# A change to a kernel

A Trainium2 kernel in Tile. Each change is traced through the code before it is run; then its result is given, and at the end why.

## The reference

~~~python
import numpy as np
import jax
import jax.numpy as jnp
def _softmax(x, axis=-1):
    return jax.nn.softmax(x, axis=axis)
def _gelu(x):
    return jax.nn.gelu(x, approximate=True)
def _silu(x):
    return jax.nn.silu(x)
def _sigmoid(x):
    return jax.nn.sigmoid(x)
def _layernorm(x, axis=-1, eps=1e-05):
    m = jnp.mean(x, axis=axis, keepdims=True)
    v = jnp.var(x, axis=axis, keepdims=True)
    return (x - m) / jnp.sqrt(v + eps)
def _scatter_add(tgt, idx, src, axis=0):
    return tgt.at[idx].add(src)
def _segment_sum(src, seg, n):
    return jax.ops.segment_sum(src, seg, n)
kernel_name = 'mk_xattn_seq_d1_seqx_r2_03d48e'
def setup_inputs(seed: int=0):
    np.random.seed(seed)
    _w = jnp.asarray
    def _rec_inputs():
        import jax
        import jax.numpy as jnp
        _rk = jax.random.key(seed)
        x = 7.22e-05 + 1 * jax.random.normal(jax.random.fold_in(_rk, 1), (4, 1024, 1024), jnp.float32)
        _lenS = 1024 - jax.random.randint(jax.random.fold_in(_rk, 7), (4,), 0, max(1, 1024 // 4) + 1, jnp.int32)
        _lenS2 = 1601 - jax.random.randint(jax.random.fold_in(_rk, 8), (4,), 0, max(1, 1601 // 4) + 1, jnp.int32)
        _ctx_2048P = jax.random.normal(jax.random.fold_in(_rk, 11), (4, 16, 1024), jnp.float32)
        _ctx_2048c = jax.random.dirichlet(jax.random.fold_in(_rk, 511), 0.3 * jnp.ones((16,), jnp.float32), (4, 1601))
        _ctx_2048t = jnp.einsum('bsk,bkd->bsd', _ctx_2048c, _ctx_2048P)
        _ctx_2048t = _ctx_2048t * jax.lax.rsqrt(jnp.mean(jnp.square(_ctx_2048t)) + 1e-12) * 0.953939
        ctx_2048 = 4.13588e-05 + 0.999923 * (_ctx_2048t + 0.3 * jax.random.normal(jax.random.fold_in(_rk, 611), (4, 1601, 1024), jnp.float32))
        _validS = jnp.arange(1024)[None, :] < _lenS[:, None]
        _validS2 = jnp.arange(1601)[None, :] < _lenS2[:, None]
        _causal = jnp.tril(jnp.ones((1024, 1024), dtype=bool))
        mask_Bx1xSxS2_ff0 = jnp.where(jnp.ones((4, 1, 1024, 1601), dtype=bool), 0.0, -1000000000.0).astype(jnp.float32)
        return (x, ctx_2048, mask_Bx1xSxS2_ff0)
    x, ctx_2048, mask_Bx1xSxS2_ff0 = _rec_inputs()
    def _L0_xattn_setup():
        import jax, jax.numpy as jnp
        import numpy as np
        H = 1024
        NH = 32
        KVH = 8
        HD = H // NH
        GROUPS = NH // KVH
        EPS = 1e-06
        B, L, S = (4, 512, 512)
        def _gqa_forward(hidden_state, encoder_hidden_state, encoder_attention_mask, Wq, bq, Wk, bk, Wv, bv, Wo, bo, gamma, beta):
            b, l, _ = hidden_state.shape
            s = encoder_hidden_state.shape[1]
            q = hidden_state @ Wq + bq
            k = encoder_hidden_state @ Wk + bk
            v = encoder_hidden_state @ Wv + bv
            q = q.reshape(b, l, KVH, GROUPS, HD).transpose(0, 2, 3, 1, 4)
            k = k.reshape(b, s, KVH, HD).transpose(0, 2, 1, 3)
            v = v.reshape(b, s, KVH, HD).transpose(0, 2, 1, 3)
            scale = 1.0 / jnp.sqrt(jnp.asarray(HD, q.dtype))
            scores = jnp.einsum('bkgld,bksd->bkgls', q, k) * scale
            scores = scores + encoder_attention_mask[:, :, None, :, :]
            attn = jax.nn.softmax(scores, axis=-1)
            out = jnp.einsum('bkgls,bksd->bkgld', attn, v)
            out = out.transpose(0, 3, 1, 2, 4).reshape(b, l, H)
            out = out @ Wo + bo
            x = out + hidden_state
            mu = jnp.mean(x, axis=-1, keepdims=True)
            var = jnp.var(x, axis=-1, keepdims=True)
            return (x - mu) * jax.lax.rsqrt(var + EPS) * gamma + beta
        key = jax.random.key(seed)
        ks = jax.random.split(key, 12)
        sd = 0.02
        return {'hidden_state': jax.random.normal(ks[0], (B, L, H), jnp.float32), 'encoder_hidden_state': jax.random.normal(ks[1], (B, S, H), jnp.float32), 'encoder_attention_mask': jnp.zeros((B, 1, L, S), jnp.float32), 'Wq': jax.random.normal(ks[2], (H, H), jnp.float32) * sd, 'bq': jnp.zeros((H,), jnp.float32), 'Wk': jax.random.normal(ks[3], (H, KVH * HD), jnp.float32) * sd, 'bk': jnp.zeros((KVH * HD,), jnp.float32), 'Wv': jax.random.normal(ks[4], (H, KVH * HD), jnp.float32) * sd, 'bv': jnp.zeros((KVH * HD,), jnp.float32), 'Wo': jax.random.normal(ks[5], (H, H), jnp.float32) * sd, 'bo': jnp.zeros((H,), jnp.float32), 'gamma': jnp.ones((H,), jnp.float32), 'beta': jnp.zeros((H,), jnp.float32)}
    _L0_xattn_all = _L0_xattn_setup()
    _L0_xattn_in = {k: v for k, v in _L0_xattn_all.items() if k in ('Wq', 'bq', 'Wk', 'bk', 'Wv', 'bv', 'Wo', 'bo', 'gamma', 'beta')}
    del _L0_xattn_all
    return {'x': x, 'ctx_2048': ctx_2048, 'mask_Bx1xSxS2_ff0': mask_Bx1xSxS2_ff0, 'L0_xattn_Wq': _L0_xattn_in['Wq'], 'L0_xattn_bq': _L0_xattn_in['bq'], 'L0_xattn_Wk': _L0_xattn_in['Wk'], 'L0_xattn_bk': _L0_xattn_in['bk'], 'L0_xattn_Wv': _L0_xattn_in['Wv'], 'L0_xattn_bv': _L0_xattn_in['bv'], 'L0_xattn_Wo': _L0_xattn_in['Wo'], 'L0_xattn_bo': _L0_xattn_in['bo'], 'L0_xattn_gamma': _L0_xattn_in['gamma'], 'L0_xattn_beta': _L0_xattn_in['beta']}
def reference(x, ctx_2048, mask_Bx1xSxS2_ff0, L0_xattn_Wq, L0_xattn_bq, L0_xattn_Wk, L0_xattn_bk, L0_xattn_Wv, L0_xattn_bv, L0_xattn_Wo, L0_xattn_bo, L0_xattn_gamma, L0_xattn_beta):
    import jax
    import jax.numpy as jnp
    def _L0_xattn_ref(hidden_state, encoder_hidden_state, encoder_attention_mask, Wq, bq, Wk, bk, Wv, bv, Wo, bo, gamma, beta):
        import jax, jax.numpy as jnp
        import numpy as np
        H = 1024
        NH = 32
        KVH = 8
        HD = H // NH
        GROUPS = NH // KVH
        EPS = 1e-06
        B, L, S = (4, 512, 512)
        def _gqa_forward(hidden_state, encoder_hidden_state, encoder_attention_mask, Wq, bq, Wk, bk, Wv, bv, Wo, bo, gamma, beta):
            b, l, _ = hidden_state.shape
            s = encoder_hidden_state.shape[1]
            q = hidden_state @ Wq + bq
            k = encoder_hidden_state @ Wk + bk
            v = encoder_hidden_state @ Wv + bv
            q = q.reshape(b, l, KVH, GROUPS, HD).transpose(0, 2, 3, 1, 4)
            k = k.reshape(b, s, KVH, HD).transpose(0, 2, 1, 3)
            v = v.reshape(b, s, KVH, HD).transpose(0, 2, 1, 3)
            scale = 1.0 / jnp.sqrt(jnp.asarray(HD, q.dtype))
            scores = jnp.einsum('bkgld,bksd->bkgls', q, k) * scale
            scores = scores + encoder_attention_mask[:, :, None, :, :]
            attn = jax.nn.softmax(scores, axis=-1)
            out = jnp.einsum('bkgls,bksd->bkgld', attn, v)
            out = out.transpose(0, 3, 1, 2, 4).reshape(b, l, H)
            out = out @ Wo + bo
            x = out + hidden_state
            mu = jnp.mean(x, axis=-1, keepdims=True)
            var = jnp.var(x, axis=-1, keepdims=True)
            return (x - mu) * jax.lax.rsqrt(var + EPS) * gamma + beta
        return _gqa_forward(hidden_state, encoder_hidden_state, encoder_attention_mask, Wq, bq, Wk, bk, Wv, bv, Wo, bo, gamma, beta)
    x = _L0_xattn_ref(x, ctx_2048, mask_Bx1xSxS2_ff0, L0_xattn_Wq, L0_xattn_bq, L0_xattn_Wk, L0_xattn_bk, L0_xattn_Wv, L0_xattn_bv, L0_xattn_Wo, L0_xattn_bo, L0_xattn_gamma, L0_xattn_beta)
    return x
_drawn_inputs = setup_inputs
def setup_inputs(seed=0):
    import zlib
    import numpy as np
    out = dict(_drawn_inputs(seed))
    spreads = {'L0_xattn_bq': (0.0, 0.8),
     'L0_xattn_bk': (0.0, 2.0),
     'L0_xattn_bv': (0.0, 0.1),
     'L0_xattn_bo': (0.0, 0.1),
     'L0_xattn_gamma': (1.0, 0.2),
     'L0_xattn_beta': (0.0, 0.1)}
    factors = {}
    for name, (base, spread) in spreads.items():
        noise = np.random.default_rng([zlib.crc32(name.encode()), seed]).standard_normal(out[name].shape)
        drawn = base * np.exp(spread * noise) if base else spread * noise
        out[name] = jnp.asarray(drawn.astype(out[name].dtype))
    for name, factor in factors.items():
        out[name] = (out[name] * factor).astype(out[name].dtype)
    return out
~~~

## The kernel

This version passes the check below.

~~~python
import heapq
from contextlib import ExitStack
import concourse.bass as bass
import concourse.tile as tile
from concourse import mybir
from concourse.masks import make_identity
from concourse._compat import with_exitstack
FP = mybir.dt.float32
I32 = mybir.dt.int32
HP = mybir.dt.float16
AF = mybir.ActivationFunctionType
ALU = mybir.AluOpType
AX = mybir.AxisListType
PSUM = bass.MemoryType.PSUM
DRAM = bass.MemoryType.DRAM
P = 128
HD = 32
G = 4
EXP_SHIFT = 10.0
X_SCALE = 16.0
W_SCALE = 256.0
V_SCALE = 64.0
Q_SCALE = 0.5
EPS = 1e-6
RSQRT_SEED = 0x5F3759DF
PAIRS = ((0, 0), (1, 0), (0, 1))
CFG = dict(LAG=5, C=4, HI=(1100, 1100), LO=(1450, 1450), NZ=4, NHL=4, NT=3, NPT=5, TL=2, ZL=2, PB=(1, 3), GAP=2, PER=(1.3, 1.3, 1.3, 1.3), CAP=1.5, BA=0.2, FEED=0.9, QA=4, OB=6, NR=3, PH=1, PL=2)
@with_exitstack
def kernel_body(ctx: ExitStack, tc: tile.TileContext, x, xT, cT, mask,
                      Wq, bq, Wk, bk, Wv, bv, Wo, bo, gamma, beta, out):
    nc = tc.nc
    B, L, D = x.shape
    S = mask.shape[2]
    KVD = Wk.shape[1]
    KV = KVD // HD
    H = KV * G
    KC = D // P
    NC = -(-S // P)
    LT = L // P
    KB = KVD // P
    LASTK = S - (NC - 1) * P
    SA = 1024
    SB = S - SA
    LH = 512 if L % 512 == 0 else L
    K_SCALE = 1.0 / (Q_SCALE * HD ** 0.5)
    UNS = 1.0 / (X_SCALE * W_SCALE)
    NQ = D // 256
    pool = lambda name, bufs, **kw: ctx.enter_context(tc.tile_pool(name=name, bufs=bufs, **kw))
    const = pool("const", 1)
    dram = pool("dram", 1, space=DRAM)
    sb = pool("sb", 2)
    sm = pool("sm", 8)
    ps_s = pool("ps_s", 2, space=PSUM)
    ps_o = pool("ps_o", CFG["PB"][0], space=PSUM)
    ps_t = pool("ps_t", CFG["PB"][1], space=PSUM)
    qd = [[dram.tile([2, 2, P, L], HP, name=f"qd_{b}_{k}") for k in range(KV // 2)] for b in range(B)]
    kd = [[dram.tile([2, P, S], HP, name=f"kd_{b}_{k}") for k in range(KB)] for b in range(B)]
    vd = [dram.tile([P, NC, KV, 2 * HD], HP, name=f"vd_{b}") for b in range(B)]
    ad = [[dram.tile([P, 2, KC, P], HP, name=f"ad_{b}_{t}") for t in range(LT)] for b in range(B)]
    wqd = [dram.tile([P, 2, KC, 256], HP, name=f"wqd_{i}") for i in range(NQ)]
    wkd = dram.tile([P, 2, 2, KC, KVD], HP, name="wkd")
    ident = const.tile([P, P], FP, name="ident")
    make_identity(nc, ident)
    bq_s = const.tile([P, KV], FP, name="bq_s")
    nc.sync.dma_start(out=bq_s, in_=bq.rearrange("(k p) -> p k", p=P))
    nc.vector.tensor_scalar_mul(bq_s, bq_s, Q_SCALE)
    bk_s = const.tile([P, KB], FP, name="bk_s")
    nc.sync.dma_start(out=bk_s, in_=bk.rearrange("(k p) -> p k", p=P))
    nc.vector.tensor_scalar_mul(bk_s, bk_s, K_SCALE)
    def bcast(src, n, name):
        t = const.tile([P, n], FP, name=name)
        nc.sync.dma_start(out=t, in_=src.rearrange("(o n) -> o n", o=1).to_broadcast([P, n]))
        return t
    bv_s = bcast(bv, KVD, "bv_s")
    nc.vector.tensor_scalar_mul(bv_s, bv_s, V_SCALE)
    bgA = const.tile([P, KC * 1024], HP, name="bgA")
    bgB = const.tile([P, KC * 1024], HP, name="bgB")
    C = CFG["C"]
    DC = NC - C
    C0 = C * P
    hls = [const.tile([P, 2, DC * P], HP, name=f"hl{i}") for i in range(CFG["NHL"])]
    for t in hls:
        nc.gpsimd.memset(t[:, :, S - C0:], 0.0)
    bo_hl = const.tile([2, D], HP, name="bo_hl")
    ones = const.tile([2, P], HP, name="ones")
    nc.gpsimd.memset(ones, W_SCALE)
    def load_bo():
        f = sb.tile([P, S], FP, tag="z", name="raw", bufs=CFG["NZ"])[:1, :D]
        nc.sync.dma_start(out=f, in_=bo.rearrange("(o n) -> o n", o=1))
        t = sb.tile([P, 2 * DC, P], HP, tag="T", name="T", bufs=CFG["NT"])[:1, :KC].rearrange("p c n -> p (c n)")
        nc.vector.tensor_scalar(bo_hl[:1], f, V_SCALE, None, ALU.mult)
        nc.vector.scalar_tensor_tensor(t, f, V_SCALE, bo_hl[:1], ALU.mult, ALU.subtract)
        nc.sync.dma_start(out=bo_hl[1:2], in_=t)
    start = [True]
    mode = [0]
    END = "end"
    now = [0]
    seq = [0]
    queues = {"act": [], "pool": [], "dve": [], "sp": []}
    def later(q, d, fn):
        if start[0]:
            fn()
        else:
            heapq.heappush(queues[q], (now[0] + d, seq[0], fn))
            seq[0] += 1
    def flush(q):
        while queues[q] and queues[q][0][0] <= now[0]:
            heapq.heappop(queues[q])[2]()
    def drain():
        while any(queues.values()):
            q = min((q for q in queues.values() if q), key=lambda q: q[0][:2])
            heapq.heappop(q)[2]()
    def split(hi, lo, raw, scale, d0, d1, open_):
        def high():
            if start[0]:
                nc.scalar.activation(hi, raw, AF.Copy, scale=scale)
            else:
                nc.gpsimd.tensor_scalar(hi, raw, scale, 1.0, ALU.mult, ALU.mult)
        def low():
            if scale == 1.0:
                nc.vector.tensor_tensor(lo, raw, hi, ALU.subtract)
            else:
                nc.vector.scalar_tensor_tensor(lo, raw, scale, hi, ALU.mult, ALU.subtract)
            open_[0] -= 1
        later("pool", d0, high)
        later("dve", d1, low)
    def pieces(src, n0, n, hl, scale):
        k = 1
        while k < KC and 2 * k * n <= (1024 if start[0] else 512):
            k *= 2
        cs = range(0, KC, k)
        open_ = [len(cs)]
        return [(src, c, k, n0, n, hl, scale, open_) for c in cs]
    def wait(open_):
        while open_[0] > 0:
            yield END
    def feed(src, c, k, n0, n, hl, scale, open_):
        if start[0]:
            t = sb.tile([P, S], FP, tag="z", name="raw", bufs=CFG["NZ"])
        else:
            t = sb.tile([P, 512], FP, tag="raw", name="raw", bufs=CFG["NR"])
        t = t[:, :k * n].rearrange("p (c n) -> p c n", c=k)
        nc.sync.dma_start(out=t, in_=src[c * P:(c + k) * P, n0:n0 + n].rearrange("(c p) n -> p c n", p=P))
        split(hl[:, 0, c:c + k, :n], hl[:, 1, c:c + k, :n], t, scale, CFG["PH"], CFG["PL"], open_)
    def feed_all(ps):
        for p in ps:
            later("sp", 0, lambda p=p: feed(*p))
            yield CFG["FEED"]
        yield from wait(ps[0][-1])
    def bg_ps():
        return ps_t.tile([P, 512], FP, tag="t", name="ps")
    def fetch(pairs):
        open_ = [len(pairs)]
        def fn(dst, src):
            nc.sync.dma_start(out=dst, in_=src)
            open_[0] -= 1
        for d, (dst, src) in enumerate(pairs):
            later("sp", d, lambda dst=dst, src=src: fn(dst, src))
        return open_
    def mm3(ps, lhs, rhs, side=(), first=True):
        n = ps.shape[1]
        side = list(side)
        every = KC // len(side) if side else KC + 1
        for c in range(KC):
            if c % every == 0 and side:
                p = side.pop(0)
                later("sp", 0, lambda p=p: feed(*p))
            for i, (u, v) in enumerate(PAIRS):
                nc.tensor.matmul(ps, lhsT=lhs(u, c), rhs=rhs(v, c),
                                 start=first and c == 0 and i == 0, stop=c == KC - 1 and i == 2)
                if c < KC - 1 or i < 2:
                    yield n / 2400
    def hilo(ps, n, bias, scale, store):
        def evac():
            t = sb.tile([P, 512], FP, tag="pt", name="pt")
            nc.scalar.activation(t[:, :n], ps[:, :n], AF.Identity, bias=bias, scale=scale)
            rest(t)
        def rest(t):
            hl = []
            def high():
                hl.append(sb.tile([P, 2, 512], HP, tag="phl", name="phl"))
                if start[0]:
                    nc.scalar.copy(hl[0][:, 0, :n], t[:, :n])
                else:
                    nc.gpsimd.tensor_scalar(hl[0][:, 0, :n], t[:, :n], 1.0, 1.0, ALU.mult, ALU.mult)
            def low():
                nc.vector.tensor_tensor(hl[0][:, 1, :n], t[:, :n], hl[0][:, 0, :n], ALU.subtract)
            later("pool", 1, high)
            later("dve", 2, low)
            later("sp", 3, lambda: store(hl[0]))
        later("act", 0, evac)
    cs = bgA.rearrange("p (s t c n) -> p s t c n", s=2, t=2, c=KC)
    xs = bgA.rearrange("p (t c n) -> p t c n", t=2, c=KC)
    wq_sl = bgB.rearrange("p (s t c n) -> p s t c n", s=2, t=2, c=KC)
    wkv = bgB.rearrange("p (w t c n) -> p w t c n", w=2, t=2, c=KC)
    wo_h = [t.rearrange("p (t c n) -> p t c n", t=2, c=KC) for t in (bgA, bgB)]
    def v_out(ps, m, b, sc):
        def evac():
            v = sb.tile([P, 512], FP, tag="pt", name="pt")[:m, :KVD]
            nc.vector.scalar_tensor_tensor(v, ps[:m, :KVD], UNS * V_SCALE, bv_s[:m], ALU.mult, ALU.add)
            v3 = v.rearrange("p (k d) -> p k d", d=HD)
            hl = []
            def high():
                hl.append(sb.tile([P, KV, 2, HD], HP, tag="phl", name="vhl"))
                if start[0]:
                    nc.scalar.copy(hl[0][:m, :, 0], v3)
                else:
                    nc.gpsimd.tensor_scalar(hl[0][:m, :, 0], v3, 1.0, 1.0, ALU.mult, ALU.mult)
            def low():
                nc.vector.tensor_tensor(hl[0][:m, :, 1], v3, hl[0][:m, :, 0], ALU.subtract)
            later("pool", 1, high)
            later("dve", 2, low)
            later("sp", 3, lambda: nc.sync.dma_start(
                out=vd[b][:m, sc], in_=hl[0][:m].rearrange("p k t d -> p k (t d)")))
        later("dve", 0, evac)
    def bg_kv(b, first=False):
        mode[0] = 0
        if first:
            for wi, w in enumerate((Wk, Wv)):
                yield from feed_all(pieces(w, 0, KVD, wkv[:, wi], W_SCALE))
            nc.sync.dma_start(out=wkd, in_=wkv)
        else:
            got = fetch([(wkv[:, w], wkd[:, w]) for w in range(2)])
        chunks = [(ci, s0, min(256, S - s0)) for ci, s0 in enumerate(range(0, S, 256))]
        todo = [pieces(cT[b], s0, n, cs[:, ci % 2], X_SCALE) for ci, s0, n in chunks]
        yield from feed_all(todo[0])
        if not first:
            yield from wait(got)
        for ci, s0, n in chunks:
            hl = cs[:, ci % 2]
            yield from wait(todo[ci][0][-1])
            nxt = todo[ci + 1] if ci + 1 < len(chunks) else []
            for kb in range(KB):
                ps = bg_ps()
                ksl = slice(kb * P, (kb + 1) * P)
                side = nxt[kb * 2:kb * 2 + 2]
                yield from mm3(ps[:, :n], lambda u, c: wkv[:, 0, u, c, ksl], lambda v, c: hl[:, v, c, :n], side)
                def store(o, kb=kb, s0=s0, n=n):
                    for u in range(2):
                        nc.sync.dma_start(out=kd[b][kb][u, :, s0:s0 + n], in_=o[:, u, :n])
                hilo(ps, n, bk_s[:, kb:kb + 1], UNS * K_SCALE, store)
                yield END
            for s1 in range(0, n, P):
                m = min(P, n - s1)
                ps = bg_ps()
                yield from mm3(ps[:m, :KVD], lambda u, c: hl[:, u, c, s1:s1 + m], lambda v, c: wkv[:, 1, v, c])
                v_out(ps, m, b, (s0 + s1) // P)
                yield END
    def bg_q(b, l0, n, first=False):
        wis = range(NQ)
        def get_w(wi):
            w = wq_sl[:, wi % 2]
            return fetch([(w[:, :, c:c + 2], wqd[wi][:, :, c:c + 2]) for c in range(0, KC, 2)])
        def wpieces(wi):
            return pieces(Wq, wi * 256, 256, wq_sl[:, wi % 2], W_SCALE)
        def keep(wi):
            later("sp", 1, lambda: nc.sync.dma_start(out=wqd[wi], in_=wq_sl[:, wi % 2]))
        if first:
            yield from feed_all(wpieces(wis[0]))
            keep(wis[0])
            got = [0]
        else:
            got = get_w(wis[0])
        yield from feed_all(pieces(xT[b], l0, n, xs, X_SCALE))
        for wi in wis:
            w = wq_sl[:, wi % 2]
            yield from wait(got)
            if first and wi != wis[0]:
                keep(wi)
            nxt = []
            if wi != wis[-1]:
                if first:
                    nxt = wpieces(wi + 1)
                    got = nxt[0][-1]
                else:
                    got = get_w(wi + 1)
            for j in range(2):
                k = wi * 2 + j
                ps = bg_ps()
                yield from mm3(ps[:, :n], lambda u, c: w[:, u, c, j * P:(j + 1) * P],
                               lambda v, c: xs[:, v, c, :n], nxt[j * 2:j * 2 + 2])
                def store(o, k=k):
                    for u in range(2):
                        nc.sync.dma_start(out=qd[b][k // 2][u, k % 2, :, l0:l0 + n], in_=o[:, u, :n])
                hilo(ps, n, bq_s[:, k:k + 1], UNS * Q_SCALE, store)
                yield END
    def o_load(b, lt):
        at = sb.tile([P, 2, KC, P], HP, tag="atl", name="atl", bufs=2)
        nc.sync.dma_start(out=at, in_=ad[b][lt])
        return at
    def y_load(b, lt):
        y = sb.tile([P, D], FP, tag="y", name="y", bufs=2)
        nc.sync.dma_start(out=y, in_=x[b, lt * P:(lt + 1) * P, :])
        return y
    def bg_os(todo):
        todo = list(todo)
        got = {}
        def load(t):
            def fn():
                got[t] = o_load(*t)
            later("sp", 0, fn)
        asked = set()
        for i, t in enumerate(todo):
            if t not in asked:
                while t not in stored:
                    yield END
                load(t)
                asked.add(t)
                for _ in range(3):
                    yield END
            while t not in got:
                yield END
            mode[0] = 1
            while i > 1 and todo[i - 2] not in finished:
                yield END
            later("sp", 0, lambda t=t: got.__setitem__((t, "y"), y_load(*t)))
            while (t, "y") not in got:
                yield END
            at, y = got[t], got[t, "y"]
            st = sm.tile([P, 2, 6], FP, tag="bn", name="bn", bufs=2)
            for n in range(2):
                sl = slice(n * 512, (n + 1) * 512)
                if n == 1 and i + 1 < len(todo) and todo[i + 1] in stored:
                    load(todo[i + 1])
                    asked.add(todo[i + 1])
                ps = bg_ps()
                nc.tensor.matmul(ps, lhsT=ones, rhs=bo_hl[:, sl], start=True, stop=False)
                yield .22
                yield from mm3(ps, lambda u, c: at[:, u, c], lambda v, c: wo_h[n][:, v, c], (), False)
                def evac(ps=ps, sl=sl, y=y):
                    nc.vector.scalar_tensor_tensor(y[:, sl], ps, 1.0 / (W_SCALE * V_SCALE), y[:, sl],
                                                   ALU.mult, ALU.add)
                later("dve", 0, evac)
                later("dve", 1, lambda n=n, sl=sl, st=st, y=y: nc.vector.bn_stats(st[:, n], y[:, sl]))
                if n == 1:
                    norm(*t, y, st)
                yield END
    def norm(b, lt, y, st):
        mv = sm.tile([P, 8], FP, tag="mv", name="mv", bufs=2)
        mean, var, v, h, r, t = (mv[:, i:i + 1] for i in range(6))
        ops = [lambda: nc.vector.bn_aggr(mv[:, 0:2], st)]
        def scaled():
            nc.vector.tensor_scalar(v, var, EPS, None, ALU.add)
            nc.vector.tensor_scalar(h, var, EPS, -0.5, ALU.add, ALU.mult)
        ops.append(scaled)
        ops.append(lambda r=r, t=t: nc.vector.tensor_scalar(t.bitcast(I32), v.bitcast(I32), 1, None,
                                                   ALU.logical_shift_right))
        ops.append(lambda r=r, t=t: nc.vector.tensor_scalar(r.bitcast(I32), t.bitcast(I32), -1, RSQRT_SEED,
                                                   ALU.mult, ALU.add))
        for _ in range(3):
            ops.append(lambda r=r, t=t: nc.vector.tensor_scalar(t, r, r, h, ALU.mult, ALU.mult))
            ops.append(lambda r=r, t=t: nc.vector.tensor_scalar(t, t, 1.5, r, ALU.add, ALU.mult))
            r, t = t, r
        for n in range(2):
            sl = slice(n * 512, (n + 1) * 512)
            ops.append(lambda sl=sl: nc.vector.scalar_tensor_tensor(
                y[:, sl], y[:, sl], mean, ga_s[:, sl], ALU.subtract, ALU.mult))
            ops.append(lambda sl=sl, r=r: nc.vector.scalar_tensor_tensor(
                y[:, sl], y[:, sl], r, be_s[:, sl], ALU.mult, ALU.add))
        d = 2
        for i, op in enumerate(ops):
            later("dve", d, op)
            d += i % 2 if i < len(ops) - 5 else 1
        def store():
            nc.sync.dma_start(out=out[b, lt * P:(lt + 1) * P, :], in_=y)
            finished.add((b, lt))
        later("sp", d, store)
    tiles = [(b, lt, h) for b in range(B) for lt in range(LT) for h in range(H)]
    kst, vst, vft, mst, qst, ost, ast, grp, acc, sums = ({} for _ in range(10))
    W = {}
    stored, finished = set(), set()
    at_done = []
    def loads(i):
        b, lt, h = tiles[i]
        k, g = divmod(h, G)
        if lt == 0 and g == 0:
            kst[b, k] = sb.tile([3 * HD, S], HP, tag="k", name="k", bufs=8)
            kb, r = k // (P // HD), k % (P // HD) * HD
            for j, u in enumerate((0, 0, 1)):
                nc.sync.dma_start(out=kst[b, k][j * HD:(j + 1) * HD], in_=kd[b][kb][u, r:r + HD])
            if k % 2 == 0:
                t = vst[b, k // 2] = sb.tile([P, NC, 2, 2 * HD], HP, tag="v", name="v", bufs=4)
                nc.sync.dma_start(out=t[:, :NC - 1], in_=vd[b][:, :NC - 1, k:k + 2])
                nc.sync.dma_start(out=t[:LASTK, NC - 1], in_=vd[b][:LASTK, NC - 1, k:k + 2])
                f = vft[b, k // 2] = sb.tile([P, C, 2, HD], FP, tag="vf", name="vf", bufs=4)
                later("pool", 3, lambda: nc.gpsimd.tensor_tensor(
                    f, t[:, :C, :, :HD], t[:, :C, :, HD:], ALU.add))
        if h == 0:
            mst[b, lt] = sb.tile([P, S], FP, tag="m", name="m")
            nc.sync.dma_start(out=mst[b, lt], in_=mask[b, lt * P:(lt + 1) * P, :])
    def load_q(i):
        b, lt, h = tiles[i]
        k = h // G
        t = qst[b, lt, k // 2] = sb.tile([3 * HD, 2 * G, P], HP, tag="q", name="q", bufs=2)
        for j, u in enumerate((0, 1, 0)):
            src = qd[b][k // 2][u].rearrange("k (g d) l -> d (k g) l", d=HD)
            nc.sync.dma_start(out=t[j * HD:(j + 1) * HD], in_=src[:, :, lt * P:(lt + 1) * P])
    def scores(i, s0, s1):
        b, lt, h = tiles[i]
        k, g = divmod(h, G)
        q, ks = qst[b, lt, k // 2][:, k % 2 * G + g], kst[b, k]
        ps = ps_s.tile([P, SA], FP, tag="s", name="ps")
        for n0 in range(s0, s1, 512):
            n = min(512, s1 - n0)
            nc.tensor.matmul(ps[:, n0 - s0:n0 - s0 + n], lhsT=q, rhs=ks[:, n0:n0 + n], start=True, stop=True)
        W[i, s0] = ps
    def ttr(i):
        b, lt, h = tiles[i]
        k, g = divmod(h, G)
        m = mst[b, lt]
        if g == 0:
            grp[b, lt, k] = sm.tile([P, 3, G], FP, tag="st", name="st", bufs=4)
        st = grp[b, lt, k]
        z = W[i, "z"] = sb.tile([P, S], FP, tag="z", name="z", bufs=CFG["NZ"])
        mx = sm.tile([P, 2], FP, tag="mx", name="mx", bufs=4)
        nc.vector.tensor_tensor_reduce(out=z[:, :SA], in0=W.pop((i, 0)), in1=m[:, :SA], scale=1.0, scalar=-3e38,
                                       op0=ALU.add, op1=ALU.max, accum_out=mx[:, 0:1])
        nc.vector.tensor_tensor_reduce(out=z[:, SA:S], in0=W.pop((i, SA))[:, :SB], in1=m[:, SA:S], scale=1.0,
                                       scalar=mx[:, 0:1], op0=ALU.add, op1=ALU.max,
                                       accum_out=mx[:, 1:2])
        nc.vector.tensor_scalar(st[:, 0, g:g + 1], mx[:, 1:2], -1.0, EXP_SHIFT, ALU.mult, ALU.add)
    def exp_hi(i):
        b, lt, h = tiles[i]
        k, g = divmod(h, G)
        st, z, hl = grp[b, lt, k], W[i, "z"], hls[i % CFG["NHL"]]
        nc.scalar.activation(z, z, AF.Exp, bias=st[:, 0, g:g + 1], accum_out=st[:, 1, g:g + 1])
        e = W[i, "hi"] = CFG["HI"][mode[0]]
        W[i, "lo"] = CFG["LO"][mode[0]]
        nc.scalar.copy(hl[:, 0, :e - C0], z[:, C0:e])
    def pool_hi(i):
        e, z, hl = W[i, "hi"], W[i, "z"], hls[i % CFG["NHL"]]
        if e < S:
            nc.gpsimd.tensor_scalar(hl[:, 0, e - C0:S - C0], z[:, e:], 1.0, 1.0, ALU.mult, ALU.mult)
    def pool_lo(i):
        e, z, hl = W[i, "lo"], W[i, "z"], hls[i % CFG["NHL"]]
        nc.gpsimd.tensor_tensor(hl[:, 1, :e - C0], z[:, C0:e], hl[:, 0, :e - C0], ALU.subtract)
    def dve_lo(i):
        e, z, hl = W[i, "lo"], W[i, "z"], hls[i % CFG["NHL"]]
        if e < S:
            nc.vector.tensor_tensor(hl[:, 1, e - C0:S - C0], z[:, e:], hl[:, 0, e - C0:S - C0], ALU.subtract)
    def turn_hl(i):
        T = W[i, "T"] = sb.tile([P, 2 * DC, P], HP, tag="T", name="T", bufs=CFG["NT"])
        nc.sync.dma_start_transpose(T, hls[i % CFG["NHL"]].rearrange("p t s -> p (t s)"))
    def turn_z(i):
        z = W[i, "z"]
        tps = W[i, "tps"] = ps_t.tile([P, C, P], FP, tag="t", name="tps")
        for c in range(C):
            nc.tensor.transpose(tps[:, c], z[:, c * P:(c + 1) * P], ident)
    def keep_pt(i):
        pt = W[i, "pt"] = sb.tile([P, C, P], FP, tag="ptp", name="ptp", bufs=CFG["NPT"])
        nc.scalar.copy(pt, W.pop((i, "tps")))
    def av32(i):
        b, lt, h = tiles[i]
        k = h // G
        f = vft[b, k // 2]
        am = ps_t.tile([P, P], FP, tag="t", name="am")
        pts = [W.pop((i - G + 1 + j, "pt")) for j in range(G)]
        for c in range(C):
            for j in range(G):
                nc.tensor.matmul(am[j * HD:(j + 1) * HD], lhsT=f[:, c, k % 2], rhs=pts[j][:, c],
                                 start=c == 0, stop=c == C - 1)
        def fn():
            ams = sums[b, lt, k] = sm.tile([P, P], FP, tag="am", name="ams", bufs=2)
            nc.scalar.copy(ams, am)
        later("act", 0, fn)
    def av16(i):
        b, lt, h = tiles[i]
        k, g = divmod(h, G)
        T = W.pop((i, "T"))
        v = vst[b, k // 2][:, :, k % 2]
        if g == 0:
            acc[b, lt, k] = ps_o.tile([P, G, 3, HD], FP, tag="acc", name="acc")
        a = acc[b, lt, k]
        for p, n in ((0, 2), (1, 1)):
            for c in range(C, NC):
                kk = P if c < NC - 1 else LASTK
                nc.tensor.matmul(a[:, g, :n], lhsT=T[:kk, p * DC + c - C], rhs=v[:kk, c, :n * HD],
                                 start=p == 0 and c == C, stop=p == 1 and c == NC - 1)
        for key in ("z", "hi", "lo"):
            W.pop((i, key))
        if g < G - 1:
            return
        nc.tensor.matmul(a[:, :, 2], lhsT=sums.pop((b, lt, k)), rhs=ident.rearrange("p (g d) -> p g d", d=HD),
                         start=True, stop=True)
        st = grp.pop((b, lt, k))
        if k % 2 == 0:
            ost[b, lt] = sb.tile([P, 2, G, HD], FP, tag="o", name="o")
        o = ost[b, lt]
        t = sm.tile([P, G, HD], FP, tag="t", name="t", bufs=1)
        def fold():
            nc.vector.reciprocal(st[:, 2], st[:, 1])
            nc.vector.tensor_reduce(t, a.rearrange("p g t d -> p g d t"), AX.X, ALU.add)
        later("dve", 0, fold)
        later("pool", 0, lambda: nc.gpsimd.tensor_tensor(
            o[:, k % 2], t, st[:, 2].unsqueeze(2).to_broadcast([P, G, HD]), ALU.mult))
        if k % 2:
            at_done.append((i + 2, b, lt, k, o))
    def turn_o(b, lt, k, o):
        if k == 1:
            ast[b, lt] = sb.tile([P, 2, KC, P], HP, tag="at", name="at", bufs=1)
        at = ast[b, lt]
        tps = ps_t.tile([P, 2, P], FP, tag="t", name="tps")
        for j in range(2):
            nc.tensor.transpose(tps[:, j], o[:, j].rearrange("p g d -> p (g d)"), ident)
        ks = slice(k - 1, k + 1)
        later("act", 0, lambda: nc.scalar.copy(at[:, 0, ks], tps))
        later("dve", 1, lambda: nc.vector.tensor_tensor(at[:, 1, ks], tps, at[:, 0, ks], ALU.subtract))
        if k == KV - 1:
            def store():
                nc.sync.dma_start(out=ad[b][lt], in_=at)
                stored.add((b, lt))
            later("sp", 1, store)
    blocks = [(l0, LH) for l0 in range(0, L, LH)]
    def run(g):
        for _ in g:
            pass
    run(bg_q(0, 0, P, True))
    run(bg_kv(0, True))
    load_bo()
    ga_s = bcast(gamma, D, "ga_s")
    be_s = bcast(beta, D, "be_s")
    start[0] = False
    def background():
        for l0, n in [(P, LH - P)] + blocks[1:]:
            if n:
                yield from bg_q(0, l0, n)
            yield ("q", l0 + n)
        todo = [(b, lt) for b in range(B - 1) for lt in range(LT)]
        for b in range(1, B):
            if b == 2:
                ready, todo = todo[:CFG["OB"]], todo[CFG["OB"]:]
                yield from bg_wo()
                yield from bg_os(ready)
            yield from bg_kv(b)
            for l0, n in blocks:
                yield from bg_q(b, l0, n)
            yield ("b", b - 1)
        yield from bg_wo()
        yield from bg_os(todo + [(B - 1, lt) for lt in range(LT)])
        yield ("all",)
    def bg_wo():
        for i in range(2):
            yield from feed_all(pieces(Wo, i * 512, 512, wo_h[i], W_SCALE))
    bg = background()
    seen = {("q", P)}
    credit = [0.0]
    hold = [0]
    def spend(limit, slot):
        used = 0.0
        if 2 * now[0] + slot < hold[0]:
            return
        while credit[0] > 0 and used < limit:
            u = next(bg, END)
            if u is END:
                hold[0] = 2 * now[0] + slot + CFG["GAP"]
                break
            if isinstance(u, tuple):
                seen.add(u)
                continue
            credit[0] -= u
            used += u
    def until(tag):
        while tag not in seen:
            u = next(bg)
            if isinstance(u, tuple):
                seen.add(u)
            drain()
        drain()
    prev = {}
    instructions = nc.cur_bb.bb.instructions
    mark = [len(instructions)]
    def chain():
        for ins in instructions[mark[0]:]:
            if ins.engine in prev:
                tc.add_manual_dep(ins, prev[ins.engine], mybir.DependencyInfo(
                    mybir.DependencyClass.NoSync, mybir.DependencyReason.DATA), reason="order")
            prev[ins.engine] = ins.name
        mark[0] = len(instructions)
    n = len(tiles)
    LAG, AHEAD, TL, ZL = CFG["LAG"], 8, CFG["TL"], CFG["ZL"]
    have = lambda i: 0 <= i < n
    i = -AHEAD
    while i < n + LAG + 6 or ("all",) not in seen or any(queues.values()):
        now[0] = i
        j = i + AHEAD
        if have(i):
            credit[0] = min(credit[0] + CFG["PER"][tiles[i][0]], CFG["CAP"])
        elif i >= n:
            credit[0] = 100.0
        if have(i):
            scores(i, 0, SA)
        if i >= 0:
            spend(CFG["BA"], 0)
        if have(i):
            scores(i, SA, S)
        if have(i - ZL):
            turn_z(i - ZL)
        if have(i - LAG):
            av16(i - LAG)
        if have(i - ZL - 1) and tiles[i - ZL - 1][2] % G == G - 1:
            av32(i - ZL - 1)
            credit[0] -= 1.2
        if at_done and at_done[0][0] <= i - LAG:
            turn_o(*at_done.pop(0)[1:])
        if i >= 0:
            spend(100.0, 1)
        if have(i):
            ttr(i)
        if have(i - 1):
            dve_lo(i - 1)
        flush("dve")
        if have(i - ZL):
            keep_pt(i - ZL)
        flush("act")
        if have(i):
            exp_hi(i)
            pool_hi(i)
        flush("pool")
        if have(i):
            pool_lo(i)
        if have(i - TL):
            turn_hl(i - TL)
        flush("sp")
        if have(j):
            b, lt, h = tiles[j]
            if h == 0 and lt == 0 and b > 0:
                until(("b", b - 1))
            loads(j)
        j = i + CFG["QA"]
        if have(j) and tiles[j][2] % 8 == 0:
            b, lt, h = tiles[j]
            if b == 0 and h == 0 and lt:
                until(("q", LH * (1 + lt * P // LH)))
            load_q(j)
        chain()
        i += 1
_NAMES = ["Wq", "bq", "Wk", "bk", "Wv", "bv", "Wo", "bo", "gamma", "beta"]
def build(nc, arrays):
    args = [nc.dram_tensor(n, a.shape, mybir.dt.from_np(a.dtype), kind="ExternalInput").ap()
            for n, a in arrays.items()]
    args.append(nc.dram_tensor("y", arrays["x"].shape, FP, kind="ExternalOutput").ap())
    with tile.TileContext(nc, schedule_with_timeline_sim=True) as tc:
        kernel_body(tc, *args)
def layout(inputs):
    import numpy as np
    x = np.ascontiguousarray(inputs["x"])
    c = np.asarray(inputs["ctx_2048"])
    mask = np.ascontiguousarray(inputs["mask_Bx1xSxS2_ff0"])
    arrays = {
        "x": x,
        "xT": np.ascontiguousarray(x.transpose(0, 2, 1)),
        "cT": np.ascontiguousarray(c.transpose(0, 2, 1)),
        "mask": mask.reshape(mask.shape[0], mask.shape[2], mask.shape[3]),
    }
    for n in _NAMES:
        arrays[n] = np.ascontiguousarray(inputs["L0_xattn_" + n])
    return arrays
def kernel(**inputs):
    import concourse.bacc as bacc
    from concourse.bass_utils import run_bass_kernel_spmd
    arrays = layout(inputs)
    nc = bacc.Bacc("TRN2", target_bir_lowering=False, num_devices=1)
    build(nc, arrays)
    r = run_bass_kernel_spmd(nc, [arrays], core_ids=[0])
    return r.results[0]["y"]
~~~

## The check

Each version is built for the chip and then run in the instruction-level simulator with its race detector on. The run must end, and the outputs must be finite and agree with the reference within bounds. A version can fail by a data race, a semaphore race, a deadlock, NaN or inf, wrong values, a read of memory that it has not written, or a refusal by the build. The simulator fills memory that was never written with NaN and refuses most reads of bytes that still belong to an earlier tile. Tile gives a tile its slot at its first write; tiles of one tag take their slots in the order in which the code first writes them, while other ready work may be reordered; a deadlock over slots is found when the kernel is built. The race detector takes semaphore waits and drains, with what follows from them, as order. Queue order serves between TensorE's matmuls and transposes, except in the row-tile case below; on another engine it does not order a compute instruction's write after an earlier compute instruction's read, whatever the distance. It also counts as data races, when nothing orders them, two engines on one PSUM bank and 32-partition quadrant, reads included; two matmuls from different row tiles of one tiling mode into one bank and quadrant; and two Pool instructions in which different Q7 cores both read or both write the same 16 partitions, the cores being counted from each operand's start partition. A wait on an engine's compute instruction covers its earlier compute instructions. Most reads of SBUF or PSUM bytes last written under another tensor's name are refused, padding included.

## Change 1, to the kernel above

~~~diff
--- before.py
+++ after.py
@@ -24,7 +24,7 @@
 EPS = 1e-6
 RSQRT_SEED = 0x5F3759DF
 PAIRS = ((0, 0), (1, 0), (0, 1))
-CFG = dict(LAG=5, C=4, HI=(1100, 1100), LO=(1450, 1450), NZ=4, NHL=4, NT=3, NPT=5, TL=2, ZL=2, PB=(1, 3), GAP=2, PER=(1.3, 1.3, 1.3, 1.3), CAP=1.5, BA=0.2, FEED=0.9, QA=4, OB=6, NR=3, PH=1, PL=2)
+CFG = dict(LAG=6, C=4, HI=(1100, 1100), LO=(1500, 1500), NZ=4, NHL=3, NT=4, NPT=5, TL=2, ZL=2, DL=2, PB=(1, 3), GAP=1, PER=(1.3, 1.3, 1.3, 1.3), CAP=1.5, BA=0.2, FEED=0.9, QA=4, OB=6, NR=3, PH=1, PL=2, SD=3)
 @with_exitstack
 def kernel_body(ctx: ExitStack, tc: tile.TileContext, x, xT, cT, mask,
                       Wq, bq, Wk, bk, Wv, bv, Wo, bo, gamma, beta, out):
@@ -53,8 +53,8 @@
     ps_s = pool("ps_s", 2, space=PSUM)
     ps_o = pool("ps_o", CFG["PB"][0], space=PSUM)
     ps_t = pool("ps_t", CFG["PB"][1], space=PSUM)
-    qd = [[dram.tile([2, 2, P, L], HP, name=f"qd_{b}_{k}") for k in range(KV // 2)] for b in range(B)]
-    kd = [[dram.tile([2, P, S], HP, name=f"kd_{b}_{k}") for k in range(KB)] for b in range(B)]
+    qd = [[dram.tile([3, 2, P, L], HP, name=f"qd_{b}_{k}") for k in range(KV // 2)] for b in range(B)]
+    kd = [dram.tile([3, KB, P, S], HP, name=f"kd_{b}") for b in range(B)]
     vd = [dram.tile([P, NC, KV, 2 * HD], HP, name=f"vd_{b}") for b in range(B)]
     ad = [[dram.tile([P, 2, KC, P], HP, name=f"ad_{b}_{t}") for t in range(LT)] for b in range(B)]
     wqd = [dram.tile([P, 2, KC, 256], HP, name=f"wqd_{i}") for i in range(NQ)]
@@ -95,6 +95,7 @@
     mode = [0]
     END = "end"
     now = [0]
+    pend = [0]
     seq = [0]
     queues = {"act": [], "pool": [], "dve": [], "sp": []}
     def later(q, d, fn):
@@ -170,49 +171,62 @@
                                  start=first and c == 0 and i == 0, stop=c == KC - 1 and i == 2)
                 if c < KC - 1 or i < 2:
                     yield n / 2400
-    def hilo(ps, n, bias, scale, store):
+    def stores(fn):
+        def go():
+            fn()
+            pend[0] -= 1
+        later("sp", CFG["SD"], go)
+    def hilo(ps, n, bias, scale, out, save=None):
+        pend[0] += 1
         def evac():
             t = sb.tile([P, 512], FP, tag="pt", name="pt")
             nc.scalar.activation(t[:, :n], ps[:, :n], AF.Identity, bias=bias, scale=scale)
             rest(t)
         def rest(t):
-            hl = []
+            o = []
             def high():
-                hl.append(sb.tile([P, 2, 512], HP, tag="phl", name="phl"))
+                o.append(out())
                 if start[0]:
-                    nc.scalar.copy(hl[0][:, 0, :n], t[:, :n])
+                    nc.scalar.copy(o[0][:, 0], t[:, :n])
                 else:
-                    nc.gpsimd.tensor_scalar(hl[0][:, 0, :n], t[:, :n], 1.0, 1.0, ALU.mult, ALU.mult)
+                    nc.gpsimd.tensor_scalar(o[0][:, 0], t[:, :n], 1.0, 1.0, ALU.mult, ALU.mult)
             def low():
-                nc.vector.tensor_tensor(hl[0][:, 1, :n], t[:, :n], hl[0][:, 0, :n], ALU.subtract)
+                nc.vector.tensor_tensor(o[0][:, 1], t[:, :n], o[0][:, 0], ALU.subtract)
             later("pool", 1, high)
             later("dve", 2, low)
-            later("sp", 3, lambda: store(hl[0]))
+            stores(lambda: save and save())
         later("act", 0, evac)
     cs = bgA.rearrange("p (s t c n) -> p s t c n", s=2, t=2, c=KC)
     xs = bgA.rearrange("p (t c n) -> p t c n", t=2, c=KC)
     wq_sl = bgB.rearrange("p (s t c n) -> p s t c n", s=2, t=2, c=KC)
     wkv = bgB.rearrange("p (w t c n) -> p w t c n", w=2, t=2, c=KC)
     wo_h = [t.rearrange("p (t c n) -> p t c n", t=2, c=KC) for t in (bgA, bgB)]
-    def v_out(ps, m, b, sc):
+    def v_out(ps, m, out, save):
+        pend[0] += 1
         def evac():
             v = sb.tile([P, 512], FP, tag="pt", name="pt")[:m, :KVD]
             nc.vector.scalar_tensor_tensor(v, ps[:m, :KVD], UNS * V_SCALE, bv_s[:m], ALU.mult, ALU.add)
             v3 = v.rearrange("p (k d) -> p k d", d=HD)
-            hl = []
+            o = []
             def high():
-                hl.append(sb.tile([P, KV, 2, HD], HP, tag="phl", name="vhl"))
+                o.append(out()[:m])
                 if start[0]:
-                    nc.scalar.copy(hl[0][:m, :, 0], v3)
+                    nc.scalar.copy(o[0][:, :, 0], v3)
                 else:
-                    nc.gpsimd.tensor_scalar(hl[0][:m, :, 0], v3, 1.0, 1.0, ALU.mult, ALU.mult)
+                    nc.gpsimd.tensor_scalar(o[0][:, :, 0], v3, 1.0, 1.0, ALU.mult, ALU.mult)
             def low():
-                nc.vector.tensor_tensor(hl[0][:m, :, 1], v3, hl[0][:m, :, 0], ALU.subtract)
+                nc.vector.tensor_tensor(o[0][:, :, 1], v3, o[0][:, :, 0], ALU.subtract)
             later("pool", 1, high)
             later("dve", 2, low)
-            later("sp", 3, lambda: nc.sync.dma_start(
-                out=vd[b][:m, sc], in_=hl[0][:m].rearrange("p k t d -> p k (t d)")))
+            stores(lambda: save and save())
         later("dve", 0, evac)
+    def shared(shape):
+        box = []
+        def get():
+            if not box:
+                box.append(sb.tile(shape, HP, tag="phl", name="phl"))
+            return box[0]
+        return get
     def bg_kv(b, first=False):
         mode[0] = 0
         if first:
@@ -230,27 +244,36 @@
             hl = cs[:, ci % 2]
             yield from wait(todo[ci][0][-1])
             nxt = todo[ci + 1] if ci + 1 < len(chunks) else []
+            get = shared([P, 2, KB, 256])
+            def k_save(get=get, s0=s0, n=n):
+                o = get()
+                nc.sync.dma_start(out=kd[b][0:2, :, :, s0:s0 + n].rearrange("u k p n -> p (u k) n"),
+                                  in_=o.rearrange("p u k n -> p (u k) n")[:, :, :n])
+                nc.sync.dma_start(out=kd[b][2, :, :, s0:s0 + n].rearrange("k p n -> p k n"), in_=o[:, 0, :, :n])
             for kb in range(KB):
                 ps = bg_ps()
                 ksl = slice(kb * P, (kb + 1) * P)
                 side = nxt[kb * 2:kb * 2 + 2]
                 yield from mm3(ps[:, :n], lambda u, c: wkv[:, 0, u, c, ksl], lambda v, c: hl[:, v, c, :n], side)
-                def store(o, kb=kb, s0=s0, n=n):
-                    for u in range(2):
-                        nc.sync.dma_start(out=kd[b][kb][u, :, s0:s0 + n], in_=o[:, u, :n])
-                hilo(ps, n, bk_s[:, kb:kb + 1], UNS * K_SCALE, store)
+                hilo(ps, n, bk_s[:, kb:kb + 1], UNS * K_SCALE,
+                     lambda kb=kb, get=get, n=n: get()[:, :, kb, :n], k_save if kb == KB - 1 else None)
                 yield END
-            for s1 in range(0, n, P):
-                m = min(P, n - s1)
+            get = shared([P, 2, KV, 2, HD])
+            k = -(-n // P)
+            def v_save(get=get, k=k, m=n - (k - 1) * P, sc=s0 // P):
+                o = get().rearrange("p s k t d -> p s (k t d)")
+                nc.sync.dma_start(out=vd[b][:m, sc:sc + k].rearrange("p s k d -> p s (k d)"), in_=o[:m, :k])
+            for i in range(k):
+                m = min(P, n - i * P)
                 ps = bg_ps()
-                yield from mm3(ps[:m, :KVD], lambda u, c: hl[:, u, c, s1:s1 + m], lambda v, c: wkv[:, 1, v, c])
-                v_out(ps, m, b, (s0 + s1) // P)
+                yield from mm3(ps[:m, :KVD], lambda u, c: hl[:, u, c, i * P:i * P + m], lambda v, c: wkv[:, 1, v, c])
+                v_out(ps, m, lambda i=i, get=get: get()[:, i], v_save if i == k - 1 else None)
                 yield END
     def bg_q(b, l0, n, first=False):
         wis = range(NQ)
         def get_w(wi):
             w = wq_sl[:, wi % 2]
-            return fetch([(w[:, :, c:c + 2], wqd[wi][:, :, c:c + 2]) for c in range(0, KC, 2)])
+            return fetch([(w[:, :, c:c + KC // 2], wqd[wi][:, :, c:c + KC // 2]) for c in range(0, KC, KC // 2)])
         def wpieces(wi):
             return pieces(Wq, wi * 256, 256, wq_sl[:, wi % 2], W_SCALE)
         def keep(wi):
@@ -279,10 +302,12 @@
                 ps = bg_ps()
                 yield from mm3(ps[:, :n], lambda u, c: w[:, u, c, j * P:(j + 1) * P],
                                lambda v, c: xs[:, v, c, :n], nxt[j * 2:j * 2 + 2])
-                def store(o, k=k):
-                    for u in range(2):
-                        nc.sync.dma_start(out=qd[b][k // 2][u, k % 2, :, l0:l0 + n], in_=o[:, u, :n])
-                hilo(ps, n, bq_s[:, k:k + 1], UNS * Q_SCALE, store)
+                get = shared([P, 2, 512])
+                def q_save(get=get, wi=wi, j=j):
+                    d, o = qd[b][wi][:, j, :, l0:l0 + n], get()
+                    nc.sync.dma_start(out=d[0:2].rearrange("u p n -> p u n"), in_=o[:, :, :n])
+                    nc.sync.dma_start(out=d[2], in_=o[:, 0, :n])
+                hilo(ps, n, bq_s[:, k:k + 1], UNS * Q_SCALE, lambda get=get: get()[:, :, :n], q_save)
                 yield END
     def o_load(b, lt):
         at = sb.tile([P, 2, KC, P], HP, tag="atl", name="atl", bufs=2)
@@ -375,9 +400,7 @@
         k, g = divmod(h, G)
         if lt == 0 and g == 0:
             kst[b, k] = sb.tile([3 * HD, S], HP, tag="k", name="k", bufs=8)
-            kb, r = k // (P // HD), k % (P // HD) * HD
-            for j, u in enumerate((0, 0, 1)):
-                nc.sync.dma_start(out=kst[b, k][j * HD:(j + 1) * HD], in_=kd[b][kb][u, r:r + HD])
+            nc.sync.dma_start(out=kst[b, k], in_=kd[b].rearrange("u h (d k) s -> (u h d) k s", k=KV)[:, k])
             if k % 2 == 0:
                 t = vst[b, k // 2] = sb.tile([P, NC, 2, 2 * HD], HP, tag="v", name="v", bufs=4)
                 nc.sync.dma_start(out=t[:, :NC - 1], in_=vd[b][:, :NC - 1, k:k + 2])
@@ -392,9 +415,8 @@
         b, lt, h = tiles[i]
         k = h // G
         t = qst[b, lt, k // 2] = sb.tile([3 * HD, 2 * G, P], HP, tag="q", name="q", bufs=2)
-        for j, u in enumerate((0, 1, 0)):
-            src = qd[b][k // 2][u].rearrange("k (g d) l -> d (k g) l", d=HD)
-            nc.sync.dma_start(out=t[j * HD:(j + 1) * HD], in_=src[:, :, lt * P:(lt + 1) * P])
+        src = qd[b][k // 2].rearrange("u j (d g) l -> (u j d) g l", g=2 * G)
+        nc.sync.dma_start(out=t, in_=src[:, :, lt * P:(lt + 1) * P])
     def scores(i, s0, s1):
         b, lt, h = tiles[i]
         k, g = divmod(h, G)
@@ -410,11 +432,15 @@
         m = mst[b, lt]
         if g == 0:
             grp[b, lt, k] = sm.tile([P, 3, G], FP, tag="st", name="st", bufs=4)
-        st = grp[b, lt, k]
         z = W[i, "z"] = sb.tile([P, S], FP, tag="z", name="z", bufs=CFG["NZ"])
         mx = sm.tile([P, 2], FP, tag="mx", name="mx", bufs=4)
         nc.vector.tensor_tensor_reduce(out=z[:, :SA], in0=W.pop((i, 0)), in1=m[:, :SA], scale=1.0, scalar=-3e38,
                                        op0=ALU.add, op1=ALU.max, accum_out=mx[:, 0:1])
+        W[i, "mx"] = mx
+    def ttr2(i):
+        b, lt, h = tiles[i]
+        k, g = divmod(h, G)
+        m, st, z, mx = mst[b, lt], grp[b, lt, k], W[i, "z"], W.pop((i, "mx"))
         nc.vector.tensor_tensor_reduce(out=z[:, SA:S], in0=W.pop((i, SA))[:, :SB], in1=m[:, SA:S], scale=1.0,
                                        scalar=mx[:, 0:1], op0=ALU.add, op1=ALU.max,
                                        accum_out=mx[:, 1:2])
@@ -524,6 +550,7 @@
         for l0, n in [(P, LH - P)] + blocks[1:]:
             if n:
                 yield from bg_q(0, l0, n)
+            yield from wait(pend)
             yield ("q", l0 + n)
         todo = [(b, lt) for b in range(B - 1) for lt in range(LT)]
         for b in range(1, B):
@@ -534,6 +561,7 @@
             yield from bg_kv(b)
             for l0, n in blocks:
                 yield from bg_q(b, l0, n)
+            yield from wait(pend)
             yield ("b", b - 1)
         yield from bg_wo()
         yield from bg_os(todo + [(B - 1, lt) for lt in range(LT)])
@@ -565,7 +593,6 @@
             if isinstance(u, tuple):
                 seen.add(u)
             drain()
-        drain()
     prev = {}
     instructions = nc.cur_bb.bb.instructions
     mark = [len(instructions)]
@@ -577,7 +604,7 @@
             prev[ins.engine] = ins.name
         mark[0] = len(instructions)
     n = len(tiles)
-    LAG, AHEAD, TL, ZL = CFG["LAG"], 8, CFG["TL"], CFG["ZL"]
+    LAG, AHEAD, TL, ZL, DL = CFG["LAG"], 8, CFG["TL"], CFG["ZL"], CFG["DL"]
     have = lambda i: 0 <= i < n
     i = -AHEAD
     while i < n + LAG + 6 or ("all",) not in seen or any(queues.values()):
@@ -606,8 +633,10 @@
             spend(100.0, 1)
         if have(i):
             ttr(i)
-        if have(i - 1):
-            dve_lo(i - 1)
+        if have(i - DL):
+            dve_lo(i - DL)
+        if have(i):
+            ttr2(i)
         flush("dve")
         if have(i - ZL):
             keep_pt(i - ZL)
@@ -653,7 +682,11 @@
         "mask": mask.reshape(mask.shape[0], mask.shape[2], mask.shape[3]),
     }
     for n in _NAMES:
-        arrays[n] = np.ascontiguousarray(inputs["L0_xattn_" + n])
+        a = np.asarray(inputs["L0_xattn_" + n])
+        w = {"q": 2 * G * HD, "k": a.shape[-1]}.get(n[-1])
+        if w:
+            a = a.reshape(-1, a.shape[-1] // w, w // HD, HD).swapaxes(-1, -2).reshape(a.shape)
+        arrays[n] = np.ascontiguousarray(a)
     return arrays
 def kernel(**inputs):
     import concourse.bacc as bacc
~~~

### Trace

Step 1. The hunks in order.
- CFG: LAG 5→6, LO 1500, NHL 4→3, NT 3→4, GAP 2→1, new DL=2 and SD=3.
- `qd` becomes [3,2,P,L]; `kd` becomes one [3,KB,P,S] per batch.
- `pend`, `stores`, `hilo`, `v_out` and `shared`: one `phl` tile per group, with one save.
- `bg_kv`: `k_save`, `v_save`. `bg_q`: `q_save`, larger `get_w` pieces.
- `loads` and `load_q`: one DMA each for `k` and `q`.
- `ttr` is split into `ttr` and `ttr2`; `dve_lo` moves to i-DL, between them.
- `background` waits on `pend`; the last `drain()` of `until` is gone.
- `layout` permutes the columns of Wq, bq, Wk and bk.

Step 2. Space. NT adds a T tile of 18*128*2 = 4608 B and NHL drops an `hl` of 2*9*128*2 = 4608 B. The `phl` shapes are 2*2*256*2, 2*8*2*32*2 and 2*512*2, each 2048 B, equal to the old maximum. Growth is zero.

Step 3. Is an `hl` buffer rewritten too early with NHL=3? At iteration i, `exp_hi(i)` fills hls[i%3], and `turn_hl(i-2)` reads hls[(i-2)%3] later in the same pass. The next writer of that buffer is `exp_hi(i+1)`, which is coded after the transpose, so Tile orders it. `dve_lo(i-2)` is coded before `turn_hl(i-2)`. T(i-2) takes the slot of T(i-6), whose reader `av16(i-6)` with LAG=6 comes earlier in the pass. z(i) replaces z(i-4), last touched at iteration i-2. These places hold.

Step 4. `ttr`/`ttr2`. `mx` passes through `W[i, "mx"]`; its first column is written by `ttr(i)` before `ttr2(i)` reads it. Both score tiles are popped once, and for its slot `scores(i+1, 0)` waits only on DVE work coded earlier. Sound.

Step 5. Is a store missing when `until` returns? `hilo` and `v_out` raise `pend`; `go` lowers it after the save. The tag comes after `yield from wait(pend)`, so all saves have been emitted. Within a group, the k-tile's second `high` (+1) and `low` (+2) precede the save (+3). In `until`, `drain()` pops by time and keeps that order. Closed by `pend[0] -= 1` after `fn()`.

Step 6. Does the permutation agree with the reads? Wq is reshaped (-1,4,8,32) and swapped, so column = pair*256 + d*8 + g. Row p of block j in `qd[b][wi]` has j*128+p = d*8+g, and `"u j (d g) l -> (u j d) g l"` with g=8 gives 3*2*16 = 96 partitions, d ascending. `scores` picks `k % 2 * G + g`, the right head. Wk is reshaped (-1,1,8,32), giving column d*8+k; `"u h (d k) s -> (u h d) k s"` again gives 96 rows. The biases get the same permutation. Strides merge (d step 8 rows, h step 128, u step 256). Heads and channels match.

Step 7. Does the third axis, u, match between q and k? The old reads were `enumerate((0, 0, 1))` for k and `enumerate((0, 1, 0))` for q. Over 96 contracted partitions that gave qh·kh + ql·kh + qh·kl, the three-term product.
Now `k_save` writes `kd[b][0:2...]` from `o` in u order, which is hi, lo, and then `kd[b][2]` from `o[:, 0, :, :n]`, hi. The k stack is hi, lo, hi.
`q_save` writes `d[0:2]` from `o[:, :, :n]`, hi, lo, and `d[2]` from `o[:, 0, :n]`, hi. The q stack is also hi, lo, hi.
In `hilo`, `high` fills `o[0][:, 0]` and `low` fills `o[0][:, 1]`, for both users, so index 0 is the high half in each. Both loads take u in plain order with no remapping.
`scores` therefore computes qh·kh + ql·kl + qh·kh, about 2·qh·kh. Q_SCALE*K_SCALE is still 1/sqrt(32), and no line halves the result. Every score is doubled before the mask and softmax.

Step 8. Is the doubling visible? bq has spread 0.8 and bk spread 2.0, so the scores vary over the context by amounts that matter; the softmax sharpens to a clearly different distribution. The values stay finite, since the row maximum is subtracted. Attention then passes through Wo and adds to x before the layernorm, a change far above fp16-split rounding.

Step 9. v. `v_save` for a full chunk has k=2, m=128; the last chunk has n=1601-1536=65, k=1, m=65, and `vd[b][:65, 12:13]` is what `loads` reads as `:LASTK`. Good.

Step 10. Can GAP=1 hang the build? An END in slot 0 sets hold to 2i+1, so slot 1 of the same iteration may run another tile. For the 65-column chunk a K tile costs 23*65/2400 = 0.62. If the preceding V tile ends in slot 0 of T, the first K tile could end in slot 1 of T and the second in T+1. That third `pt` tile (bufs 2) would wait for the V tile's `low`, hence for its Pool `high` at T+1. That `high` sits behind `pool_hi(T+1)`, which needs `exp_hi(T+1)`, which is behind the third evacuation on ACT: a cycle. It needs the V tile to end within the 0.2 of slot 0, with neither T nor T+1 charged the 1.2 of `av32`. There are three such places (b=1,2,3), and the credit phase there is not established here. Possible, not shown.

Step 11. Legality. The new DMAs have at most three dimensions after merging, with partitions in dim 0 on the SBUF side; the split partition axes are on the DRAM side. No refusal appears.

Step 12. Weighing. The duplicated hi, lo, hi order in both stacks is certain on any schedule that runs, and no later line undoes it. The slot cycle of step 10 would come sooner, at the build, but depends on an unlucky credit phase. The forecast is finite but wrong outputs.

Verdict before the run: it gives wrong values (chance of passing: 3 in 100).

### Result

The version gave wrong values.

~~~text
output 0 (4, 1024, 1024): relative error 6.839e-02 (under 2e-2 is asked for); farthest at (2, 139, 71): 0.6524586081504822 for 0.08724737167358398
~~~

## Trying a fix

Step 7 found this fault: output 0's relative error of 6.839e-02, against 2e-2, comes from both stacks holding hi, lo, hi. A repair must pair high with low once each way; storing q as hi, hi, lo in `q_save` does so and leaves k alone.

~~~diff
--- before.py
+++ after.py
@@ -306,6 +306,6 @@
                 def q_save(get=get, wi=wi, j=j):
                     d, o = qd[b][wi][:, j, :, l0:l0 + n], get()
-                    nc.sync.dma_start(out=d[0:2].rearrange("u p n -> p u n"), in_=o[:, :, :n])
-                    nc.sync.dma_start(out=d[2], in_=o[:, 0, :n])
+                    nc.sync.dma_start(out=d[1:3].rearrange("u p n -> p u n"), in_=o[:, :, :n])
+                    nc.sync.dma_start(out=d[0], in_=o[:, 0, :n])
                 hilo(ps, n, bq_s[:, k:k + 1], UNS * Q_SCALE, lambda get=get: get()[:, :, :n], q_save)
                 yield END
~~~

With q as hi, hi, lo and k as hi, lo, hi, the 96 rows sum qh·kh + qh·kl + ql·kh, the old product. The two stores still cover all three planes, with the same shapes, count and order of issue, so no space or slot use changes and the schedule that already ran should stay. The remaining risk is a second error in values hidden under the first; the permutation and the v path show none. Chance of passing: 95 in 100.

The patched version passed the check.

The patched version passed the check and was not run on a chip. The run confirms that changing which halves `q_save` stores restores accuracy; it does not test the other hunks one by one. The patch cures the fault, adds no order and gives up nothing of the change: both merged loads stay. Placing the halves differently in `k_save` instead would serve equally; mending both the same way would bring the doubling back.

## Why change 1 failed

The rule comes from the code: the matmul in `scores` contracts all 96 partitions, so band u of one stack multiplies band u of the other, and the two band orders must differ so that each cross term appears once.

Before the change the loads protected this, with `(0, 0, 1)` for k against `(0, 1, 0)` for q. The merged single loads dropped that remapping.

The fault is arithmetic in the kernel, so a chip would give the same wrong result (not run).

The trace in hindsight. Step 7 decided the case: it set the old band orders beside the new ones, and the patched version changes only the stored order of one stack.

Step 8 gives one false reason: `bk` does not make the scores vary over the context. It adds q·bk to every score of a row, and the softmax cancels that. The variation comes from the part of k that `Wk` makes from the context, against a q that `bq` enlarges. Doubling that part still changes the weights, so the step's conclusion holds.

Step 10 left one doubt open, a `pt` slot cycle that rests on a credit phase not worked out. The result settles it for this schedule: the build gave a program that ran to its outputs. The patched version has the same GAP=1 and `pt` code, and passed. The message names only the error and a position, so the doubling is tied to it by the code and the repair.

To carry over. When a split product is stacked along the contraction axis and the band order moves from the loads to the stores, write out both operands' bands side by side and multiply them pairwise: hi·hi, lo·hi and hi·lo must each appear once.
